# Circular pair selection with masked overlay copies, a float32r two-part one-hot lookup, and a sixth one-hot table

A Trainium2 kernel in raw Bass, reviewed for correctness before it was run.

## The reference

~~~python
import numpy as np
import jax
import jax.numpy as jnp
def _softmax(x, axis=-1):
    return jax.nn.softmax(x, axis=axis)
def _gelu(x):
    return jax.nn.gelu(x, approximate=True)
def _silu(x):
    return jax.nn.silu(x)
def _sigmoid(x):
    return jax.nn.sigmoid(x)
def _layernorm(x, axis=-1, eps=1e-05):
    m = jnp.mean(x, axis=axis, keepdims=True)
    v = jnp.var(x, axis=axis, keepdims=True)
    return (x - m) / jnp.sqrt(v + eps)
def _scatter_add(tgt, idx, src, axis=0):
    return tgt.at[idx].add(src)
def _segment_sum(src, seg, n):
    return jax.ops.segment_sum(src, seg, n)
kernel_name = 'mk_dlrm_tower_d1_rec_r8_937e51'
def setup_inputs(seed: int=0):
    np.random.seed(seed)
    _w = jnp.asarray
    def _rec_inputs():
        import jax
        import jax.numpy as jnp
        _tk = jax.random.key(seed)
        ids = jnp.stack([jax.random.randint(jax.random.fold_in(_tk, 200 + f), (512,), 0, v, jnp.int32) for f, v in enumerate([1250, 1000, 1250, 125000, 12500, 1250, 1000, 1000, 12500, 12500, 1000, 1250, 12500, 1000, 12500, 1000, 1000, 1250, 12500, 12500, 1250, 1000, 1000, 12500, 1000, 1000])], axis=1)
        tbl_0 = 0.05 * jax.random.normal(jax.random.fold_in(_tk, 500 + 0), (1250, 128), jnp.float32)
        tbl_1 = 0.05 * jax.random.normal(jax.random.fold_in(_tk, 500 + 1), (1000, 128), jnp.float32)
        tbl_2 = 0.05 * jax.random.normal(jax.random.fold_in(_tk, 500 + 2), (1250, 128), jnp.float32)
        tbl_3 = 0.05 * jax.random.normal(jax.random.fold_in(_tk, 500 + 3), (125000, 128), jnp.float32)
        tbl_4 = 0.05 * jax.random.normal(jax.random.fold_in(_tk, 500 + 4), (12500, 128), jnp.float32)
        tbl_5 = 0.05 * jax.random.normal(jax.random.fold_in(_tk, 500 + 5), (1250, 128), jnp.float32)
        tbl_6 = 0.05 * jax.random.normal(jax.random.fold_in(_tk, 500 + 6), (1000, 128), jnp.float32)
        tbl_7 = 0.05 * jax.random.normal(jax.random.fold_in(_tk, 500 + 7), (1000, 128), jnp.float32)
        tbl_8 = 0.05 * jax.random.normal(jax.random.fold_in(_tk, 500 + 8), (12500, 128), jnp.float32)
        tbl_9 = 0.05 * jax.random.normal(jax.random.fold_in(_tk, 500 + 9), (12500, 128), jnp.float32)
        tbl_10 = 0.05 * jax.random.normal(jax.random.fold_in(_tk, 500 + 10), (1000, 128), jnp.float32)
        tbl_11 = 0.05 * jax.random.normal(jax.random.fold_in(_tk, 500 + 11), (1250, 128), jnp.float32)
        tbl_12 = 0.05 * jax.random.normal(jax.random.fold_in(_tk, 500 + 12), (12500, 128), jnp.float32)
        tbl_13 = 0.05 * jax.random.normal(jax.random.fold_in(_tk, 500 + 13), (1000, 128), jnp.float32)
        tbl_14 = 0.05 * jax.random.normal(jax.random.fold_in(_tk, 500 + 14), (12500, 128), jnp.float32)
        tbl_15 = 0.05 * jax.random.normal(jax.random.fold_in(_tk, 500 + 15), (1000, 128), jnp.float32)
        tbl_16 = 0.05 * jax.random.normal(jax.random.fold_in(_tk, 500 + 16), (1000, 128), jnp.float32)
        tbl_17 = 0.05 * jax.random.normal(jax.random.fold_in(_tk, 500 + 17), (1250, 128), jnp.float32)
        tbl_18 = 0.05 * jax.random.normal(jax.random.fold_in(_tk, 500 + 18), (12500, 128), jnp.float32)
        tbl_19 = 0.05 * jax.random.normal(jax.random.fold_in(_tk, 500 + 19), (12500, 128), jnp.float32)
        tbl_20 = 0.05 * jax.random.normal(jax.random.fold_in(_tk, 500 + 20), (1250, 128), jnp.float32)
        tbl_21 = 0.05 * jax.random.normal(jax.random.fold_in(_tk, 500 + 21), (1000, 128), jnp.float32)
        tbl_22 = 0.05 * jax.random.normal(jax.random.fold_in(_tk, 500 + 22), (1000, 128), jnp.float32)
        tbl_23 = 0.05 * jax.random.normal(jax.random.fold_in(_tk, 500 + 23), (12500, 128), jnp.float32)
        tbl_24 = 0.05 * jax.random.normal(jax.random.fold_in(_tk, 500 + 24), (1000, 128), jnp.float32)
        tbl_25 = 0.05 * jax.random.normal(jax.random.fold_in(_tk, 500 + 25), (1000, 128), jnp.float32)
        _rk = jax.random.fold_in(_tk, 7)
        r_dense_features = -0.000520686 + 1.00062 * jax.random.normal(jax.random.fold_in(_rk, 101), (512, 128), jnp.float32)
        W_top1 = 0.0405887 * jax.random.normal(jax.random.fold_in(_tk, 801), (607, 512), jnp.float32)
        W_top2 = 0.0441942 * jax.random.normal(jax.random.fold_in(_tk, 802), (512, 256), jnp.float32)
        W_top3 = 0.0625 * jax.random.normal(jax.random.fold_in(_tk, 803), (256, 1), jnp.float32)
        b_top1 = jnp.zeros((512,), jnp.float32)
        b_top2 = jnp.zeros((256,), jnp.float32)
        return (r_dense_features, ids, tbl_0, tbl_1, tbl_2, tbl_3, tbl_4, tbl_5, tbl_6, tbl_7, tbl_8, tbl_9, tbl_10, tbl_11, tbl_12, tbl_13, tbl_14, tbl_15, tbl_16, tbl_17, tbl_18, tbl_19, tbl_20, tbl_21, tbl_22, tbl_23, tbl_24, tbl_25, W_top1, b_top1, W_top2, b_top2, W_top3)
    r_dense_features, ids, tbl_0, tbl_1, tbl_2, tbl_3, tbl_4, tbl_5, tbl_6, tbl_7, tbl_8, tbl_9, tbl_10, tbl_11, tbl_12, tbl_13, tbl_14, tbl_15, tbl_16, tbl_17, tbl_18, tbl_19, tbl_20, tbl_21, tbl_22, tbl_23, tbl_24, tbl_25, W_top1, b_top1, W_top2, b_top2, W_top3 = _rec_inputs()
    def _L0_rec_setup():
        import jax, jax.numpy as jnp
        import numpy as np
        NUM_SPARSE = 26
        EMBED_DIM = 128
        BATCH = 2048
        key = jax.random.key(seed)
        k1, k2 = jax.random.split(key)
        dense_features = jax.random.normal(k1, (BATCH, EMBED_DIM), dtype=jnp.float32)
        sparse_features = jax.random.normal(k2, (BATCH, NUM_SPARSE, EMBED_DIM), dtype=jnp.float32)
        return {'dense_features': dense_features, 'sparse_features': sparse_features}
    _L0_rec_all = _L0_rec_setup()
    _L0_rec_in = {k: v for k, v in _L0_rec_all.items() if k in ()}
    del _L0_rec_all
    return {'r_dense_features': r_dense_features, 'ids': ids, 'tbl_0': tbl_0, 'tbl_1': tbl_1, 'tbl_2': tbl_2, 'tbl_3': tbl_3, 'tbl_4': tbl_4, 'tbl_5': tbl_5, 'tbl_6': tbl_6, 'tbl_7': tbl_7, 'tbl_8': tbl_8, 'tbl_9': tbl_9, 'tbl_10': tbl_10, 'tbl_11': tbl_11, 'tbl_12': tbl_12, 'tbl_13': tbl_13, 'tbl_14': tbl_14, 'tbl_15': tbl_15, 'tbl_16': tbl_16, 'tbl_17': tbl_17, 'tbl_18': tbl_18, 'tbl_19': tbl_19, 'tbl_20': tbl_20, 'tbl_21': tbl_21, 'tbl_22': tbl_22, 'tbl_23': tbl_23, 'tbl_24': tbl_24, 'tbl_25': tbl_25, 'W_top1': W_top1, 'b_top1': b_top1, 'W_top2': W_top2, 'b_top2': b_top2, 'W_top3': W_top3}
def reference(r_dense_features, ids, tbl_0, tbl_1, tbl_2, tbl_3, tbl_4, tbl_5, tbl_6, tbl_7, tbl_8, tbl_9, tbl_10, tbl_11, tbl_12, tbl_13, tbl_14, tbl_15, tbl_16, tbl_17, tbl_18, tbl_19, tbl_20, tbl_21, tbl_22, tbl_23, tbl_24, tbl_25, W_top1, b_top1, W_top2, b_top2, W_top3):
    import jax
    import jax.numpy as jnp
    def _L0_rec_ref(dense_features, sparse_features):
        import jax, jax.numpy as jnp
        import numpy as np
        NUM_SPARSE = 26
        EMBED_DIM = 128
        BATCH = 2048
        F = NUM_SPARSE + 1
        combined = jnp.concatenate([dense_features[:, None, :], sparse_features], axis=1)
        interactions = jnp.einsum('bfd,bgd->bfg', combined, combined)
        iu, ju = jnp.triu_indices(F, k=1)
        interactions_flat = interactions[:, iu, ju]
        return jnp.concatenate([dense_features, interactions_flat], axis=1)
    e = jnp.stack([tbl_0[ids[:, 0]], tbl_1[ids[:, 1]], tbl_2[ids[:, 2]], tbl_3[ids[:, 3]], tbl_4[ids[:, 4]], tbl_5[ids[:, 5]], tbl_6[ids[:, 6]], tbl_7[ids[:, 7]], tbl_8[ids[:, 8]], tbl_9[ids[:, 9]], tbl_10[ids[:, 10]], tbl_11[ids[:, 11]], tbl_12[ids[:, 12]], tbl_13[ids[:, 13]], tbl_14[ids[:, 14]], tbl_15[ids[:, 15]], tbl_16[ids[:, 16]], tbl_17[ids[:, 17]], tbl_18[ids[:, 18]], tbl_19[ids[:, 19]], tbl_20[ids[:, 20]], tbl_21[ids[:, 21]], tbl_22[ids[:, 22]], tbl_23[ids[:, 23]], tbl_24[ids[:, 24]], tbl_25[ids[:, 25]]], axis=1)
    z = _L0_rec_ref(r_dense_features, e)
    z = z.reshape(z.shape[0], -1)
    h = jnp.concatenate([z, r_dense_features], axis=1)
    h = jnp.maximum(h @ W_top1 + b_top1, 0.0)
    h = jnp.maximum(h @ W_top2 + b_top2, 0.0)
    y = h @ W_top3
    return y
_drawn_inputs = setup_inputs
def setup_inputs(seed=0):
    import zlib
    import numpy as np
    out = dict(_drawn_inputs(seed))
    spreads = {'b_top1': (0.0, 0.1), 'b_top2': (0.0, 0.1)}
    factors = {}
    for name, (base, spread) in spreads.items():
        noise = np.random.default_rng([zlib.crc32(name.encode()), seed]).standard_normal(out[name].shape)
        drawn = base * np.exp(spread * noise) if base else spread * noise
        out[name] = jnp.asarray(drawn.astype(out[name].dtype))
    for name, factor in factors.items():
        out[name] = (out[name] * factor).astype(out[name].dtype)
    return out
~~~

## The kernel before

This version passed the check below.

~~~python
from contextlib import ExitStack
import numpy as np
import concourse.bass as bass
from concourse import mybir
ALU = mybir.AluOpType
ACT = mybir.ActivationFunctionType
F32 = mybir.dt.float32
BF16 = mybir.dt.bfloat16
I32 = mybir.dt.int32
U32 = mybir.dt.uint32
P = 128
BATCH, DIM, TABLES = 512, 128, 26
TILES = BATCH // P
FEATURES = TABLES + 1
H1, H2 = 512, 256
ROWS = [1250, 1000, 1250, 125000, 12500, 1250, 1000, 1000, 12500, 12500, 1000, 1250, 12500,
        1000, 12500, 1000, 1000, 1250, 12500, 12500, 1250, 1000, 1000, 12500, 1000, 1000]
ONEHOT = [1, 6, 7, 10, 13]
GATHERED = [t for t in range(TABLES) if t not in ONEHOT]
NOH, NG = len(ONEHOT), len(GATHERED)
CHUNKS = 8
OH_P = ROWS[ONEHOT[0]] // CHUNKS
PARTS = 3
SLOT_FEATURE = [0] + [1 + t for t in ONEHOT] + [1 + t for t in GATHERED]
SLOTS = 32
VECTORS = FEATURES - 1
QUADS = P // 4
HALF = QUADS // 2
BLOCKS = -(-VECTORS // 4)
GROUP = 4
GROUPS = [list(range(g, min(g + GROUP, NG))) for g in range(0, NG, GROUP)]
RING = 3
def block_partitions(r):
    return 32 * min(4, VECTORS - 4 * r)
def plan_steps():
    ahead = [("prep", i) for i in range(2)] + [("dense",)]
    waves = [("group", 0, g) for g in range(len(GROUPS))] + [("group", 1, g) for g in range(len(GROUPS))]
    mixed = []
    for i in range(NOH):
        mixed += [("onehot", i)]
        if i + 2 < NOH:
            mixed += [("prep", i + 2)]
        take = 1 if i == 0 else 2
        mixed += waves[:take]
        waves = waves[take:]
    steps = ahead + mixed
    for t in range(TILES):
        own = [w for w in waves if w[1] == t]
        waves = [w for w in waves if w[1] != t]
        nxt = [w for w in waves if w[1] == t + 1] if t + 1 < TILES else []
        steps += own + [("gram", t, 0)]
        if t:
            steps += [("turn", t - 1), ("layer2", t - 1)]
        steps += nxt[:2] + [("gram", t, 1)] + nxt[2:4] + [("layer1", t)]
        waves = [w for w in waves if w not in nxt[:4]]
        if t + 2 < TILES:
            waves += [("group", t + 2, g) for g in range(len(GROUPS))]
    return steps + [("turn", TILES - 1), ("layer2", TILES - 1)]
STEPS = plan_steps()
def plan_ring():
    number, emptied_by = {}, {}
    for s in STEPS:
        if s[0] in ("dense", "onehot", "group", "layer1", "turn"):
            number[s] = len(number)
            if s[0] == "group":
                emptied_by[s] = "vector" if s[2] % 2 else "scalar"
            else:
                emptied_by[s] = "vector" if s[0] == "layer1" else "scalar"
    return number, emptied_by
USE, EMPTIED_BY = plan_ring()
USES = sorted(USE, key=USE.get)
def emptied(engine, last_use):
    return sum(EMPTIED_BY[s] == engine for s in USES[:last_use + 1])
def build(nc, dense, ids_cols, ids_rows, tables, w_pairs, w_dense_a, w_dense_b, b1, w2, b2, w3, out):
    ctx = ExitStack()
    with ctx:
        def sb(name, shape, dt=F32):
            return ctx.enter_context(nc.sbuf_tensor(name, shape, dt))
        def sem(name):
            return ctx.enter_context(nc.semaphore(name))
        idx = sb("idx", [P, TILES * TABLES], I32)
        ids_bc = sb("ids_bc", [P, NOH, BATCH], I32)
        first_row = sb("first_row", [P, 1])
        ident = sb("ident", [P, P])
        dense_sb = sb("dense_sb", [P, TILES, DIM])
        gath = sb("gath", [P, 2, NG, DIM])
        xT = sb("xT", [P, BATCH, SLOTS])
        table = sb("table", [P, 2, CHUNKS * DIM])
        parts = sb("parts", [P, 2, PARTS, CHUNKS * DIM], BF16)
        offset = sb("offset", [P, 2, BATCH], BF16)
        onehot = sb("onehot", [P, 2, CHUNKS, BATCH], BF16)
        pairs = sb("pairs", [P, 2, BLOCKS, P])
        wp = sb("wp", [P, BLOCKS, H1])
        wd = sb("wd", [P, 3, H1])
        b1_bc = sb("b1_bc", [P, H1])
        w2_sb = sb("w2_sb", [P, H1 // P, H2])
        b2_bc = sb("b2_bc", [P, H2])
        w3_bc = sb("w3_bc", [P, H2])
        h1 = sb("h1", [P, H1])
        h1T = sb("h1T", [P, H1])
        h2 = sb("h2", [P, H2])
        h2w = sb("h2w", [P, H2])
        y = sb("y", [P, TILES])
        bank = [ctx.enter_context(nc.psum_tensor(f"bank{i}", [P, 512], F32)) for i in range(RING)]
        gram = ctx.enter_context(nc.psum_tensor("gram", [P, HALF, P], F32))
        h2_ps = ctx.enter_context(nc.psum_tensor("h2_ps", [P, H2], F32))
        idx_loaded = sem("idx_loaded")
        ids_loaded = [sem(f"ids_loaded{i}") for i in range(NOH)]
        table_loaded = [sem(f"table_loaded{i}") for i in range(NOH)]
        dense_loaded = sem("dense_loaded")
        wd_loaded = sem("wd_loaded")
        wp_loaded = sem("wp_loaded")
        b1_loaded = sem("b1_loaded")
        w2_loaded = sem("w2_loaded")
        b2_loaded = sem("b2_loaded")
        w3_loaded = sem("w3_loaded")
        rows_in = [[sem(f"rows_in{p}_{g}") for g in range(len(GROUPS))] for p in range(2)]
        ident_zeroed = sem("ident_zeroed")
        ident_ready = sem("ident_ready")
        first_row_ready = sem("first_row_ready")
        pads_zeroed = sem("pads_zeroed")
        wd_summed = sem("wd_summed")
        offset_ready = sem("offset_ready")
        onehots_ready = sem("onehots_ready")
        high_ready = sem("high_ready")
        rest_ready = sem("rest_ready")
        middle_ready = sem("middle_ready")
        parts_ready = sem("parts_ready")
        onehot_used = sem("onehot_used")
        bank_full = sem("bank_full")
        freed = {"scalar": sem("freed_by_scalar"), "vector": sem("freed_by_vector")}
        gram_full = sem("gram_full")
        pairs_out = {"scalar": sem("pairs_by_scalar"), "vector": sem("pairs_by_vector")}
        h2_full = sem("h2_full")
        h2_biased = sem("h2_biased")
        y_ready = sem("y_ready")
        y_stored = sem("y_stored")
        block = ctx.enter_context(nc.Block())
        @block.sync
        def _(sp):
            sp.dma_start(idx[:], ids_cols).then_inc(idx_loaded, 16)
            def load_table(i):
                if i >= 2:
                    sp.wait_ge(parts_ready, i - 1)
                sp.dma_start(table[0:OH_P, i % 2, :],
                             tables[ONEHOT[i]].rearrange("(p c) d -> p (c d)", c=CHUNKS)
                             ).then_inc(table_loaded[i], 16)
                sp.dma_start(ids_bc[0:OH_P, i, :], ids_rows[i:i + 1, :].broadcast_to([OH_P, BATCH])
                             ).then_inc(ids_loaded[i], 16)
            load_table(0)
            load_table(1)
            sp.dma_start(dense_sb[:], dense).then_inc(dense_loaded, 16)
            sp.dma_start(wd[:, 0, :], w_dense_a).then_inc(wd_loaded, 16)
            sp.dma_start(wd[:, 1, :], w_dense_b).then_inc(wd_loaded, 16)
            load_table(2)
            sp.dma_start(wp[:, 0:BLOCKS - 1, :], w_pairs[:, 0:BLOCKS - 1, :]).then_inc(wp_loaded, 16)
            last = block_partitions(BLOCKS - 1)
            sp.dma_start(wp[0:last, BLOCKS - 1, :], w_pairs[0:last, BLOCKS - 1, :]).then_inc(wp_loaded, 16)
            for i in range(3, NOH):
                load_table(i)
            sp.dma_start(b1_bc[:], b1.broadcast_to([P, H1])).then_inc(b1_loaded, 16)
            sp.dma_start(w2_sb[:], w2).then_inc(w2_loaded, 16)
            sp.dma_start(b2_bc[:], b2.broadcast_to([P, H2])).then_inc(b2_loaded, 16)
            sp.dma_start(w3_bc[:], w3.broadcast_to([P, H2])).then_inc(w3_loaded, 16)
            for t in range(TILES):
                sp.wait_ge(y_ready, t + 1)
                sp.dma_start(out[t * P:(t + 1) * P, :], y[:, t:t + 1]).then_inc(y_stored, 16)
            sp.wait_ge(y_stored, 16 * TILES)
        @block.gpsimd
        def _(pool):
            nc.gpsimd.memset(ident[:], 0.0).then_inc(ident_zeroed, 1)
            nc.gpsimd.iota(first_row[:], [[0, 1]], base=0, channel_multiplier=CHUNKS,
                           allow_small_or_imprecise_dtypes=True).then_inc(first_row_ready, 1)
            pool.wait_ge(ident_zeroed, 1)
            nc.gpsimd.affine_select(out=ident[:], in_=ident[:], compare_op=ALU.not_equal, fill=1.0, base=0,
                                    pattern=[[-1, P]], channel_multiplier=1).then_inc(ident_ready, 1)
            pool.wait_ge(idx_loaded, 16)
            for t in range(TILES):
                for g, group in enumerate(GROUPS):
                    if t >= 2:
                        pool.wait_ge(bank_full, USE[("group", t - 2, g)] + 1)
                    for s in group:
                        nc.gpsimd.indirect_dma_start(
                            gath[:, t % 2, s, :], None, tables[GATHERED[s]],
                            bass.IndirectOffsetOnAxis(
                                idx[:, t * TABLES + GATHERED[s]:t * TABLES + GATHERED[s] + 1].bitcast(U32), 0),
                        ).then_inc(rows_in[t % 2][g], 16)
        def copy_pairs(engine, copy, wait, s):
            _, t, half = s
            n = 2 * t + half
            wait(gram_full, n + 1)
            if t >= 2 and half == 0:
                wait(bank_full, USE[("layer1", t - 2)] + 1)
            for j in ((0, 1) if engine == "scalar" else (2, 3)):
                for k in range(4):
                    count = len(range(k, VECTORS, 4))
                    src = gram[32 * j:32 * j + 32, :, VECTORS * j + k:VECTORS * j + k + 4 * (count - 1) + 1:4]
                    b0 = 4 * HALF * half + j
                    dst = pairs[32 * k:32 * k + 32, t % 2, 0:count, b0:b0 + 4 * (HALF - 1) + 1:4]
                    last = copy(dst, src.rearrange("p q r -> p r q"))
            last.then_inc(pairs_out[engine], 1)
        def empty_bank(engine, copy, wait, s):
            src = bank[USE[s] % RING]
            wait(bank_full, USE[s] + 1)
            if s[0] == "dense":
                dst = xT[:, :, 0]
            elif s[0] == "onehot":
                dst = xT[:, :, 1 + s[1]]
            else:
                _, t, g = s
                s0, n = 1 + NOH + GROUPS[g][0], len(GROUPS[g])
                dst = xT[:, t * P:(t + 1) * P, s0:s0 + n].rearrange("p b s -> p s b")
                src = src[:, 0:n * P].rearrange("p (s b) -> p s b", s=n)
            copy(dst, src if s[0] == "group" else src[:]).then_inc(freed[engine], 1)
        @block.scalar
        def _(act):
            def copy(dst, src):
                return nc.scalar.copy(dst, src)
            for s in STEPS:
                if s[0] == "prep":
                    i = s[1]
                    act.wait_ge(table_loaded[i], 16)
                    if i >= 2:
                        act.wait_ge(onehot_used, i - 1)
                    nc.scalar.copy(parts[0:OH_P, i % 2, 0, :], table[0:OH_P, i % 2, :]).then_inc(high_ready, 1)
                    act.wait_ge(rest_ready, i + 1)
                    nc.scalar.copy(parts[0:OH_P, i % 2, 1, :], table[0:OH_P, i % 2, :]).then_inc(middle_ready, 1)
                elif s[0] == "turn":
                    t = s[1]
                    act.wait_ge(bank_full, USE[s] + 1)
                    if t:
                        act.wait_ge(h2_full, t)
                    nc.scalar.activation(h1T[:], bank[USE[s] % RING][:], ACT.Relu).then_inc(freed["scalar"], 1)
                elif s[0] == "gram":
                    copy_pairs("scalar", copy, act.wait_ge, s)
                elif s in USE and EMPTIED_BY[s] == "scalar":
                    empty_bank("scalar", copy, act.wait_ge, s)
        @block.vector
        def _(dve):
            def copy(dst, src):
                return nc.vector.tensor_copy(dst, src)
            nc.vector.memset(xT[:, :, FEATURES:SLOTS], 0.0).then_inc(pads_zeroed, 1)
            dve.wait_ge(first_row_ready, 1)
            for s in STEPS:
                if s[0] == "prep":
                    i = s[1]
                    b = i % 2
                    dve.wait_ge(ids_loaded[i], 16)
                    nc.vector.tensor_scalar(offset[0:OH_P, b, :], ids_bc[0:OH_P, i, :], first_row[0:OH_P, :],
                                            None, ALU.subtract).then_inc(offset_ready, 1)
                    dve.wait_ge(offset_ready, i + 1)
                    if i >= 2:
                        dve.wait_ge(onehot_used, i - 1)
                    for c in range(CHUNKS):
                        last = nc.vector.tensor_scalar(onehot[0:OH_P, b, c, :], offset[0:OH_P, b, :], float(c),
                                                       None, ALU.is_equal)
                    last.then_inc(onehots_ready, 1)
                    dve.wait_ge(high_ready, i + 1)
                    nc.vector.tensor_tensor(table[0:OH_P, b, :], table[0:OH_P, b, :], parts[0:OH_P, b, 0, :],
                                            ALU.subtract).then_inc(rest_ready, 1)
                    dve.wait_ge(middle_ready, i + 1)
                    nc.vector.tensor_tensor(parts[0:OH_P, b, 2, :], table[0:OH_P, b, :], parts[0:OH_P, b, 1, :],
                                            ALU.subtract).then_inc(parts_ready, 1)
                elif s[0] == "layer1":
                    dve.wait_ge(bank_full, USE[s] + 1)
                    if s[1] == 0:
                        dve.wait_ge(b1_loaded, 16)
                    else:
                        dve.wait_ge(bank_full, USE[("turn", s[1] - 1)] + 1)
                    nc.vector.tensor_tensor(h1[:], bank[USE[s] % RING][:], b1_bc[:], ALU.add
                                            ).then_inc(freed["vector"], 1)
                elif s[0] == "layer2":
                    t = s[1]
                    if t == 0:
                        dve.wait_ge(b2_loaded, 16)
                        dve.wait_ge(w3_loaded, 16)
                    dve.wait_ge(h2_full, t + 1)
                    if t:
                        dve.wait_ge(y_ready, t)
                    nc.vector.tensor_tensor(h2[:], h2_ps[:], b2_bc[:], ALU.add).then_inc(h2_biased, 1)
                    dve.wait_ge(h2_biased, t + 1)
                    nc.vector.scalar_tensor_tensor(out=h2w[:], in0=h2[:], scalar=0.0, in1=w3_bc[:], op0=ALU.max,
                                                   op1=ALU.mult, accum_out=y[:, t:t + 1]).then_inc(y_ready, 1)
                elif s[0] == "gram":
                    copy_pairs("vector", copy, dve.wait_ge, s)
                elif s in USE and EMPTIED_BY[s] == "vector":
                    empty_bank("vector", copy, dve.wait_ge, s)
                if s == ("dense",):
                    dve.wait_ge(wd_loaded, 32)
                    nc.vector.tensor_tensor(wd[:, 2, :], wd[:, 0, :], wd[:, 1, :], ALU.add).then_inc(wd_summed, 1)
        @block.tensor
        def _(pe):
            def wait_emptied(last_use):
                for engine in freed:
                    if emptied(engine, last_use):
                        pe.wait_ge(freed[engine], emptied(engine, last_use))
            pe.wait_ge(ident_ready, 1)
            for s in STEPS:
                if s in USE:
                    dst = bank[USE[s] % RING]
                    if USE[s] >= RING:
                        wait_emptied(USE[s] - RING)
                if s[0] == "dense":
                    pe.wait_ge(dense_loaded, 16)
                    for t in range(TILES):
                        last = nc.tensor.transpose(dst[:, t * P:(t + 1) * P], dense_sb[:, t, :], ident[:])
                    last.then_inc(bank_full, 1)
                elif s[0] == "onehot":
                    i = s[1]
                    pe.wait_ge(onehots_ready, i + 1)
                    pe.wait_ge(parts_ready, i + 1)
                    for c in range(CHUNKS):
                        for part in range(PARTS):
                            last = nc.tensor.matmul(dst[:], parts[0:OH_P, i % 2, part, c * DIM:(c + 1) * DIM],
                                                    onehot[0:OH_P, i % 2, c, :],
                                                    start=(c == 0 and part == 0),
                                                    stop=(c == CHUNKS - 1 and part == PARTS - 1))
                    last.then_inc(bank_full, 1)
                    pe.wait_ge(bank_full, USE[s] + 1)
                    pe.sem_inc(onehot_used, 1)
                elif s[0] == "group":
                    _, t, g = s
                    pe.wait_ge(rows_in[t % 2][g], 16 * len(GROUPS[g]) * (t // 2 + 1))
                    for n, slot in enumerate(GROUPS[g]):
                        last = nc.tensor.transpose(dst[:, n * P:(n + 1) * P], gath[:, t % 2, slot, :], ident[:])
                    last.then_inc(bank_full, 1)
                elif s[0] == "gram":
                    _, t, half = s
                    n = 2 * t + half
                    if n == 0:
                        pe.wait_ge(pads_zeroed, 1)
                    wait_emptied(max(USE[x] for x in USE if x[0] in ("dense", "onehot") or
                                     (x[0] == "group" and x[1] == t)))
                    if n:
                        for engine in pairs_out:
                            pe.wait_ge(pairs_out[engine], n)
                    for q in range(HALF):
                        b0 = t * P + 4 * (half * HALF + q)
                        quad = xT[:, b0:b0 + 4, :]
                        last = nc.tensor.matmul(gram[:, q, 0:4 * VECTORS], quad, quad[:, :, 1:FEATURES],
                                                start=True, stop=True)
                    last.then_inc(gram_full, 1)
                elif s[0] == "layer1":
                    t = s[1]
                    if t == 0:
                        pe.wait_ge(wd_summed, 1)
                        pe.wait_ge(wp_loaded, 32)
                    nc.tensor.matmul(dst[:], xT[:, t * P:(t + 1) * P, 0], wd[:, 2, :], start=True, stop=False)
                    for engine in pairs_out:
                        pe.wait_ge(pairs_out[engine], 2 * t + 2)
                    for r in range(BLOCKS):
                        k = block_partitions(r)
                        last = nc.tensor.matmul(dst[:], pairs[0:k, t % 2, r, :], wp[0:k, r, :],
                                                start=False, stop=(r == BLOCKS - 1))
                    last.then_inc(bank_full, 1)
                elif s[0] == "turn":
                    wait_emptied(USE[("layer1", s[1])])
                    for c in range(H1 // P):
                        last = nc.tensor.transpose(dst[:, c * P:(c + 1) * P], h1[:, c * P:(c + 1) * P], ident[:])
                    last.then_inc(bank_full, 1)
                elif s[0] == "layer2":
                    t = s[1]
                    if t == 0:
                        pe.wait_ge(w2_loaded, 16)
                    else:
                        pe.wait_ge(h2_biased, t)
                    wait_emptied(USE[("turn", t)])
                    for c in range(H1 // P):
                        last = nc.tensor.matmul(h2_ps[:], h1T[:, c * P:(c + 1) * P], w2_sb[:, c, :],
                                                start=(c == 0), stop=(c == H1 // P - 1))
                    last.then_inc(h2_full, 1)
def pair_rows():
    first = np.cumsum([0] + [FEATURES - 1 - f for f in range(FEATURES - 1)])
    rows = np.full((P, BLOCKS), -1)
    for v in range(VECTORS):
        for slot in range(v + 1):
            lo, hi = sorted((SLOT_FEATURE[slot], SLOT_FEATURE[v + 1]))
            rows[32 * (v % 4) + slot, v // 4] = DIM + first[lo] + hi - lo - 1
    return rows
def kernel(**inputs):
    import concourse.bacc as bacc
    from concourse.bass_utils import run_bass_kernel_spmd
    w1 = np.asarray(inputs["W_top1"])
    ids = np.asarray(inputs["ids"])
    rows = pair_rows()
    w_pairs = np.zeros((P, BLOCKS, H1), w1.dtype)
    w_pairs[rows >= 0] = w1[rows[rows >= 0]]
    arrays = {
        "dense": np.asarray(inputs["r_dense_features"]).reshape(TILES, P, DIM).transpose(1, 0, 2),
        "ids_cols": ids.reshape(TILES, P, TABLES).transpose(1, 0, 2).reshape(P, TILES * TABLES),
        "ids_rows": ids.T[ONEHOT],
        **{f"tbl_{t}": np.asarray(inputs[f"tbl_{t}"]) for t in range(TABLES)},
        "w_pairs": w_pairs,
        "w_dense_a": w1[:DIM],
        "w_dense_b": w1[-DIM:],
        "b1": np.asarray(inputs["b_top1"]).reshape(1, H1),
        "w2": np.asarray(inputs["W_top2"]).reshape(H1 // P, P, H2).transpose(1, 0, 2),
        "b2": np.asarray(inputs["b_top2"]).reshape(1, H2),
        "w3": np.asarray(inputs["W_top3"]).reshape(1, H2),
    }
    arrays = {f"in_{k}": np.ascontiguousarray(v) for k, v in arrays.items()}
    nc = bacc.Bacc("TRN2", target_bir_lowering=False, num_devices=1)
    aps = {k[3:]: nc.dram_tensor(k, v.shape, mybir.dt.from_np(v.dtype), kind="ExternalInput").ap()
           for k, v in arrays.items()}
    out = nc.dram_tensor("out", (BATCH, 1), F32, kind="ExternalOutput").ap()
    build(nc, aps["dense"], aps["ids_cols"], aps["ids_rows"], [aps[f"tbl_{t}"] for t in range(TABLES)],
          aps["w_pairs"], aps["w_dense_a"], aps["w_dense_b"], aps["b1"], aps["w2"], aps["b2"], aps["w3"], out)
    return run_bass_kernel_spmd(nc, [arrays], core_ids=[0]).results[0]["out"]
~~~

## The change

The change shrinks the pair matrix from 26 vectors per sample to 14. It uses the circular structure of the 27 features: each block column takes a base column from the Gram matrix, and a mask overlays a second column on the rows where that one supplies the pair. ScalarE copies the base, and VectorE overlays it with `copy_predicated`, so layer 1 needs four weight blocks instead of seven. The one-hot lookup moves from three bf16 parts to two float32r parts, and a sixth 1000-row table joins it, with `ids_bc` reduced to two slots.

~~~diff
--- before.py
+++ after.py
@@ -4,9 +4,9 @@
 from concourse import mybir
 ALU = mybir.AluOpType
 ACT = mybir.ActivationFunctionType
 F32 = mybir.dt.float32
-BF16 = mybir.dt.bfloat16
+F32R = mybir.dt.float32r
 I32 = mybir.dt.int32
 U32 = mybir.dt.uint32
 P = 128
 BATCH, DIM, TABLES = 512, 128, 26
@@ -14,17 +14,18 @@
 FEATURES = TABLES + 1
 H1, H2 = 512, 256
 ROWS = [1250, 1000, 1250, 125000, 12500, 1250, 1000, 1000, 12500, 12500, 1000, 1250, 12500,
         1000, 12500, 1000, 1000, 1250, 12500, 12500, 1250, 1000, 1000, 12500, 1000, 1000]
-ONEHOT = [1, 6, 7, 10, 13]
+ONEHOT = [1, 6, 7, 10, 13, 15]
 GATHERED = [t for t in range(TABLES) if t not in ONEHOT]
 NOH, NG = len(ONEHOT), len(GATHERED)
 CHUNKS = 8
 OH_P = ROWS[ONEHOT[0]] // CHUNKS
-PARTS = 3
+PARTS = 2
 SLOT_FEATURE = [0] + [1 + t for t in ONEHOT] + [1 + t for t in GATHERED]
 SLOTS = 32
-VECTORS = FEATURES - 1
+REACH = FEATURES // 2
+VECTORS = REACH + 1
 QUADS = P // 4
 HALF = QUADS // 2
 BLOCKS = -(-VECTORS // 4)
 GROUP = 4
@@ -78,18 +79,19 @@
             return ctx.enter_context(nc.sbuf_tensor(name, shape, dt))
         def sem(name):
             return ctx.enter_context(nc.semaphore(name))
         idx = sb("idx", [P, TILES * TABLES], I32)
-        ids_bc = sb("ids_bc", [P, NOH, BATCH], I32)
+        ids_bc = sb("ids_bc", [P, 2, BATCH], I32)
         first_row = sb("first_row", [P, 1])
         ident = sb("ident", [P, P])
         dense_sb = sb("dense_sb", [P, TILES, DIM])
         gath = sb("gath", [P, 2, NG, DIM])
         xT = sb("xT", [P, BATCH, SLOTS])
         table = sb("table", [P, 2, CHUNKS * DIM])
-        parts = sb("parts", [P, 2, PARTS, CHUNKS * DIM], BF16)
-        offset = sb("offset", [P, 2, BATCH], BF16)
-        onehot = sb("onehot", [P, 2, CHUNKS, BATCH], BF16)
+        parts = sb("parts", [P, 2, PARTS, CHUNKS * DIM], F32R)
+        offset = sb("offset", [P, 2, BATCH])
+        onehot = sb("onehot", [P, 2, CHUNKS, BATCH], F32R)
+        overlaid = sb("overlaid", [P, REACH], I32)
         pairs = sb("pairs", [P, 2, BLOCKS, P])
         wp = sb("wp", [P, BLOCKS, H1])
         wd = sb("wd", [P, 3, H1])
         b1_bc = sb("b1_bc", [P, H1])
@@ -122,16 +124,17 @@
         wd_summed = sem("wd_summed")
         offset_ready = sem("offset_ready")
         onehots_ready = sem("onehots_ready")
         high_ready = sem("high_ready")
-        rest_ready = sem("rest_ready")
-        middle_ready = sem("middle_ready")
         parts_ready = sem("parts_ready")
         onehot_used = sem("onehot_used")
         bank_full = sem("bank_full")
         freed = {"scalar": sem("freed_by_scalar"), "vector": sem("freed_by_vector")}
         gram_full = sem("gram_full")
-        pairs_out = {"scalar": sem("pairs_by_scalar"), "vector": sem("pairs_by_vector")}
+        base_copied = sem("base_copied")
+        mask_filled = sem("mask_filled")
+        mask_ready = sem("mask_ready")
+        pairs_ready = sem("pairs_ready")
         h2_full = sem("h2_full")
         h2_biased = sem("h2_biased")
         y_ready = sem("y_ready")
         y_stored = sem("y_stored")
@@ -141,12 +144,13 @@
             sp.dma_start(idx[:], ids_cols).then_inc(idx_loaded, 16)
             def load_table(i):
                 if i >= 2:
                     sp.wait_ge(parts_ready, i - 1)
+                    sp.wait_ge(offset_ready, i - 1)
                 sp.dma_start(table[0:OH_P, i % 2, :],
                              tables[ONEHOT[i]].rearrange("(p c) d -> p (c d)", c=CHUNKS)
                              ).then_inc(table_loaded[i], 16)
-                sp.dma_start(ids_bc[0:OH_P, i, :], ids_rows[i:i + 1, :].broadcast_to([OH_P, BATCH])
+                sp.dma_start(ids_bc[0:OH_P, i % 2, :], ids_rows[i:i + 1, :].broadcast_to([OH_P, BATCH])
                              ).then_inc(ids_loaded[i], 16)
             load_table(0)
             load_table(1)
             sp.dma_start(dense_sb[:], dense).then_inc(dense_loaded, 16)
@@ -173,8 +177,19 @@
                            allow_small_or_imprecise_dtypes=True).then_inc(first_row_ready, 1)
             pool.wait_ge(ident_zeroed, 1)
             nc.gpsimd.affine_select(out=ident[:], in_=ident[:], compare_op=ALU.not_equal, fill=1.0, base=0,
                                     pattern=[[-1, P]], channel_multiplier=1).then_inc(ident_ready, 1)
+            for j in range(4):
+                mask = overlaid[32 * j:32 * j + 32, :]
+                nc.gpsimd.memset(mask, 1).then_inc(mask_filled, 1)
+                pool.wait_ge(mask_filled, 3 * j + 1)
+                nc.gpsimd.affine_select(out=mask, in_=mask, compare_op=ALU.is_gt, fill=0.0, base=0,
+                                        pattern=[[-1, REACH]], channel_multiplier=1).then_inc(mask_filled, 1)
+                pool.wait_ge(mask_filled, 3 * j + 2)
+                nc.gpsimd.affine_select(out=mask, in_=mask, compare_op=ALU.is_ge, fill=0.0, base=REACH,
+                                        pattern=[[1, REACH]], channel_multiplier=-1).then_inc(mask_filled, 1)
+                pool.wait_ge(mask_filled, 3 * j + 3)
+                pool.sem_inc(mask_ready, 1)
             pool.wait_ge(idx_loaded, 16)
             for t in range(TILES):
                 for g, group in enumerate(GROUPS):
                     if t >= 2:
@@ -184,22 +199,25 @@
                             gath[:, t % 2, s, :], None, tables[GATHERED[s]],
                             bass.IndirectOffsetOnAxis(
                                 idx[:, t * TABLES + GATHERED[s]:t * TABLES + GATHERED[s] + 1].bitcast(U32), 0),
                         ).then_inc(rows_in[t % 2][g], 16)
-        def copy_pairs(engine, copy, wait, s):
+        def pair_blocks(s):
             _, t, half = s
-            n = 2 * t + half
-            wait(gram_full, n + 1)
-            if t >= 2 and half == 0:
-                wait(bank_full, USE[("layer1", t - 2)] + 1)
-            for j in ((0, 1) if engine == "scalar" else (2, 3)):
+            for j in range(4):
                 for k in range(4):
-                    count = len(range(k, VECTORS, 4))
-                    src = gram[32 * j:32 * j + 32, :, VECTORS * j + k:VECTORS * j + k + 4 * (count - 1) + 1:4]
+                    base = list(range(k, VECTORS, 4))
+                    over = list(range(k, REACH, 4))
                     b0 = 4 * HALF * half + j
-                    dst = pairs[32 * k:32 * k + 32, t % 2, 0:count, b0:b0 + 4 * (HALF - 1) + 1:4]
-                    last = copy(dst, src.rearrange("p q r -> p r q"))
-            last.then_inc(pairs_out[engine], 1)
+                    at = slice(b0, b0 + 4 * (HALF - 1) + 1, 4)
+                    def columns(vectors, shift):
+                        c = FEATURES * j + vectors[0] + shift
+                        return gram[32 * j:32 * j + 32, :, c:c + 4 * (len(vectors) - 1) + 1:4
+                                    ].rearrange("p q r -> p r q")
+                    dst = pairs[32 * k:32 * k + 32, t % 2, :, :]
+                    mask = overlaid[32 * j:32 * j + 32, k:over[-1] + 1:4].unsqueeze(2).broadcast_to(
+                        [32, len(over), HALF])
+                    yield (dst[:, 0:len(base), at], columns(base, REACH),
+                           dst[:, 0:len(over), at], columns(over, 0), mask)
         def empty_bank(engine, copy, wait, s):
             src = bank[USE[s] % RING]
             wait(bank_full, USE[s] + 1)
             if s[0] == "dense":
@@ -222,18 +240,21 @@
                     act.wait_ge(table_loaded[i], 16)
                     if i >= 2:
                         act.wait_ge(onehot_used, i - 1)
                     nc.scalar.copy(parts[0:OH_P, i % 2, 0, :], table[0:OH_P, i % 2, :]).then_inc(high_ready, 1)
-                    act.wait_ge(rest_ready, i + 1)
-                    nc.scalar.copy(parts[0:OH_P, i % 2, 1, :], table[0:OH_P, i % 2, :]).then_inc(middle_ready, 1)
                 elif s[0] == "turn":
                     t = s[1]
                     act.wait_ge(bank_full, USE[s] + 1)
                     if t:
                         act.wait_ge(h2_full, t)
                     nc.scalar.activation(h1T[:], bank[USE[s] % RING][:], ACT.Relu).then_inc(freed["scalar"], 1)
                 elif s[0] == "gram":
-                    copy_pairs("scalar", copy, act.wait_ge, s)
+                    _, t, half = s
+                    act.wait_ge(gram_full, 2 * t + half + 1)
+                    if t >= 2 and half == 0:
+                        act.wait_ge(bank_full, USE[("layer1", t - 2)] + 1)
+                    for n, (dst, src, *_) in enumerate(pair_blocks(s)):
+                        nc.scalar.copy(dst, src).then_inc(base_copied, 1)
                 elif s in USE and EMPTIED_BY[s] == "scalar":
                     empty_bank("scalar", copy, act.wait_ge, s)
         @block.vector
         def _(dve):
@@ -245,9 +266,9 @@
                 if s[0] == "prep":
                     i = s[1]
                     b = i % 2
                     dve.wait_ge(ids_loaded[i], 16)
-                    nc.vector.tensor_scalar(offset[0:OH_P, b, :], ids_bc[0:OH_P, i, :], first_row[0:OH_P, :],
+                    nc.vector.tensor_scalar(offset[0:OH_P, b, :], ids_bc[0:OH_P, i % 2, :], first_row[0:OH_P, :],
                                             None, ALU.subtract).then_inc(offset_ready, 1)
                     dve.wait_ge(offset_ready, i + 1)
                     if i >= 2:
                         dve.wait_ge(onehot_used, i - 1)
@@ -255,13 +276,11 @@
                         last = nc.vector.tensor_scalar(onehot[0:OH_P, b, c, :], offset[0:OH_P, b, :], float(c),
                                                        None, ALU.is_equal)
                     last.then_inc(onehots_ready, 1)
                     dve.wait_ge(high_ready, i + 1)
-                    nc.vector.tensor_tensor(table[0:OH_P, b, :], table[0:OH_P, b, :], parts[0:OH_P, b, 0, :],
-                                            ALU.subtract).then_inc(rest_ready, 1)
-                    dve.wait_ge(middle_ready, i + 1)
-                    nc.vector.tensor_tensor(parts[0:OH_P, b, 2, :], table[0:OH_P, b, :], parts[0:OH_P, b, 1, :],
-                                            ALU.subtract).then_inc(parts_ready, 1)
+                    nc.vector.tensor_tensor(parts[0:OH_P, b, 1, :], table[0:OH_P, b, :],
+                                            parts[0:OH_P, b, 0, :].bitcast(F32), ALU.subtract
+                                            ).then_inc(parts_ready, 1)
                 elif s[0] == "layer1":
                     dve.wait_ge(bank_full, USE[s] + 1)
                     if s[1] == 0:
                         dve.wait_ge(b1_loaded, 16)
@@ -281,9 +300,15 @@
                     dve.wait_ge(h2_biased, t + 1)
                     nc.vector.scalar_tensor_tensor(out=h2w[:], in0=h2[:], scalar=0.0, in1=w3_bc[:], op0=ALU.max,
                                                    op1=ALU.mult, accum_out=y[:, t:t + 1]).then_inc(y_ready, 1)
                 elif s[0] == "gram":
-                    copy_pairs("vector", copy, dve.wait_ge, s)
+                    _, t, half = s
+                    if s == ("gram", 0, 0):
+                        dve.wait_ge(mask_ready, 4)
+                    for n, (_, _, dst, src, mask) in enumerate(pair_blocks(s)):
+                        dve.wait_ge(base_copied, 16 * (2 * t + half) + n + 1)
+                        last = nc.vector.copy_predicated(dst, mask, src)
+                    last.then_inc(pairs_ready, 1)
                 elif s in USE and EMPTIED_BY[s] == "vector":
                     empty_bank("vector", copy, dve.wait_ge, s)
                 if s == ("dense",):
                     dve.wait_ge(wd_loaded, 32)
@@ -331,24 +356,22 @@
                         pe.wait_ge(pads_zeroed, 1)
                     wait_emptied(max(USE[x] for x in USE if x[0] in ("dense", "onehot") or
                                      (x[0] == "group" and x[1] == t)))
                     if n:
-                        for engine in pairs_out:
-                            pe.wait_ge(pairs_out[engine], n)
+                        pe.wait_ge(pairs_ready, n)
                     for q in range(HALF):
                         b0 = t * P + 4 * (half * HALF + q)
                         quad = xT[:, b0:b0 + 4, :]
-                        last = nc.tensor.matmul(gram[:, q, 0:4 * VECTORS], quad, quad[:, :, 1:FEATURES],
+                        last = nc.tensor.matmul(gram[:, q, 0:4 * FEATURES], quad, quad[:, :, 0:FEATURES],
                                                 start=True, stop=True)
                     last.then_inc(gram_full, 1)
                 elif s[0] == "layer1":
                     t = s[1]
                     if t == 0:
                         pe.wait_ge(wd_summed, 1)
                         pe.wait_ge(wp_loaded, 32)
                     nc.tensor.matmul(dst[:], xT[:, t * P:(t + 1) * P, 0], wd[:, 2, :], start=True, stop=False)
-                    for engine in pairs_out:
-                        pe.wait_ge(pairs_out[engine], 2 * t + 2)
+                    pe.wait_ge(pairs_ready, 2 * t + 2)
                     for r in range(BLOCKS):
                         k = block_partitions(r)
                         last = nc.tensor.matmul(dst[:], pairs[0:k, t % 2, r, :], wp[0:k, r, :],
                                                 start=False, stop=(r == BLOCKS - 1))
@@ -371,12 +394,15 @@
                     last.then_inc(h2_full, 1)
 def pair_rows():
     first = np.cumsum([0] + [FEATURES - 1 - f for f in range(FEATURES - 1)])
     rows = np.full((P, BLOCKS), -1)
-    for v in range(VECTORS):
-        for slot in range(v + 1):
-            lo, hi = sorted((SLOT_FEATURE[slot], SLOT_FEATURE[v + 1]))
-            rows[32 * (v % 4) + slot, v // 4] = DIM + first[lo] + hi - lo - 1
+    for m in range(VECTORS):
+        for slot in range(FEATURES):
+            column = m if m < slot <= m + REACH and m < REACH else m + REACH
+            if (slot - column) % FEATURES in range(1, REACH + 1):
+                lo, hi = sorted((SLOT_FEATURE[slot], SLOT_FEATURE[column]))
+                rows[32 * (m % 4) + slot, m // 4] = DIM + first[lo] + hi - lo - 1
+    assert sorted(rows[rows >= 0]) == list(range(DIM, DIM + FEATURES * REACH))
     return rows
 def kernel(**inputs):
     import concourse.bacc as bacc
     from concourse.bass_utils import run_bass_kernel_spmd
~~~

## The check

The check is the build for the chip, then a run in the instruction-level simulator with its race detector on. The run must end, and the outputs must be finite and agree with the reference within bounds. The ways it can end:

A. it passes
B. a data race: two accesses to the same memory (SBUF, PSUM or DRAM) that nothing orders, a PSUM bank conflict among them
C. a semaphore race: a wait that different increments can meet, or an increment or clear that is not ordered with a wait and can change what the wait sees
D. deadlock or hang: instructions wait on each other for ever, whether the build finds the cycle, the simulator stops, or the run times out
E. NaN or inf turns up in an output or on the way
F. wrong values: finite, but they differ from the reference by more than the check allows
G. a read of memory that was never written or still holds another tile's data, or an access out of bounds
H. the build refuses the kernel: no space, an operand or instruction that the hardware rules do not allow, or a check of the builder such as low-precision accumulation
I. the chip stops the program with an error

## The review, before the run

**Gram PSUM, the riskiest place.** `gram` is [128, 16, 128] fp32, which is four banks. Every block from `pair_blocks` reads all sixteen `q`, so every block touches all four banks in quadrant `j`.

Before, ScalarE took `j` 0 and 1 and VectorE took 2 and 3, so the two engines never met in a quadrant. Now both walk all sixteen blocks, with `j` outer and `k` inner.

ScalarE runs `nc.scalar.copy(dst, src).then_inc(base_copied, 1)` back to back with no wait between blocks. VectorE starts block n after `dve.wait_ge(base_copied, 16 * (2 * t + half) + n + 1)`. That orders VectorE n after ScalarE n, but nothing orders VectorE n against ScalarE n+1.

Take n = 0. VectorE reads `gram[0:32, :, 0:13:4]` while ScalarE, in block 1, reads `gram[0:32, :, 14:27:4]`. These are the same four banks and the same quadrant 0, unordered. Three of every four successive blocks share a quadrant, and ScalarE may run further ahead still.

The columns are disjoint and both accesses are reads, so no bytes race. The Trainium skill's PSUM page, however, counts ScalarE-read against VectorE-read on one bank and quadrant as a collision, disjoint columns included. The open question is whether the detector counts read against read. The earlier version gives no evidence, because it kept the quadrants apart.

**Gram write after read.** PE waits `pairs_ready >= n`. VectorE's last block waited for all sixteen base copies, so both readers are finished. Safe.

**`pairs`.** Base then overlay on the same elements is ordered by `base_copied`. Blocks with different `j` interleave at step 4 and are disjoint. The old code interleaved the same way and passed. Reuse at t >= 2 is guarded by ScalarE's wait on layer1 t-2, and VectorE follows ScalarE. Layer 1 waits `pairs_ready >= 2t+2`.

**Indices.** The highest base column is 27·3+26 = 107, inside the 108 written. Base lengths are 4, 4, 3, 3 and overlay lengths 4, 3, 3, 3, so the overlay stays inside written data. Block 3 uses 64 partitions, namely m = 12 and 13.

**Pair map.** The mask is m < slot <= m+13 for m in 0..12, the same test as in `pair_rows`. The overlay gives 169 pairs, base columns 13..25 give 169, and column 26 gives 13. The total is 351, and the assertion checks it. Leftover entries such as slot = m are finite and meet zero weights. Pad slots are zeroed.

**Mask build.** `mask_filled` reaches 3j+1, 3j+2 and 3j+3 with a wait after each. `mask_ready` reaches 4 before the first overlay. This assumes that `affine_select` numbers partitions from the start of its operand. It also assumes that int32 is accepted there and as a predicate.

**`copy_predicated` operands.** There is one SBUF input (the mask) and one PSUM input, both in quadrant j. Neither the SBUF start-partition rule nor the one-PSUM-input rule is broken.

**One-hot path.** `ids_bc` slot reuse waits `offset_ready >= i-1`. `table` reuse waits `parts_ready >= i-1`, which follows ScalarE's read through `high_ready`. Both parts wait for `onehot_used` before overwriting. Table 15 has 1000 rows, so 125 partitions of 8 fit.

**Numerics.** All float32r operands are written as float32r. The high part plus the rounded remainder keeps error small, and 0 and 1 are exact.

**Steps.** There are now five groups of four. All ten groups for t = 0 and 1 are placed before the first gram, and later ones are still emitted once. Every wait points to an earlier step, or to an upstream engine in the same step, so no cycle appears.

**Space.** SBUF sums to about 183 KiB per partition. PSUM is 3+4+1 = 8 banks.

The least trusted place is the simultaneous reading of `gram` by ScalarE and VectorE in one quadrant.

A 0.34, B 0.51, C 0.01, D 0.02, E 0.01, F 0.04, G 0.01, H 0.05, I 0.01

Forecast: B

## The result

The version failed with a data race.

~~~text
PsumBankConflict: PSUM bank conflict (core 0): DVE READ(gram) and the earlier Activation READ(gram) both use PSUM bank 3, partitions 0-31, and nothing orders them: the earlier instruction is Activation instruction #23 and engine DVE is only synchronized with Activation instructions through #20. Two engines may not access one 2048-byte PSUM bank within the same 32-partition quadrant at the same time, reads included and whether or not their bytes overlap (here partitions 0-31 on Activation and 0-31 on DVE): the bank is one single-ported RAM per partition and the hardware does not arbitrate. On trn2 the NEFF runs to completion and NRT reports TRAINIUM_NC_ERROR_TYPE_PSUM_COLLISION (NRT_EXEC_COMPLETED_WITH_ERR, code 1004), a colliding read can return corrupted data and a colliding Activation or DVE write is mostly dropped; measured for every pairing of a PE write, an Activation read or write and a DVE read or write in one block, clean across quadrants and across banks. Order the two with a semaphore wait, or put them on different banks. (neuron-cc's scheduler fences such pairs, in a pass concourse does not run; Tile serializes the accesses to each PSUM bank.)
Prior Instruction I-426 : ACT TensorCopy out=[dt.float32@pairs_set+98304:[[1024, 32], [128, 3], [4, 16]]] in=[dt.float32@gram_set+16:[[2048, 32], [4, 3], [128, 16]]]  update:S[base_copied]++1
Current Instruction I-681 : DVE CopyPredicated wait:S[base_copied]>=1 out=[dt.float32@pairs_set:[[1024, 32], [128, 4], [4, 16]]] in=[dt.int32@overlaid_set:[[13, 32], [4, 4], [0, 16]], dt.float32@gram_set:[[2048, 32], [4, 4], [128, 16]]] 
~~~

## The repair

A later version passed the same check. Against the failing version:

~~~diff
--- before.py
+++ after.py
@@ -253,7 +253,9 @@
                     if t >= 2 and half == 0:
                         act.wait_ge(bank_full, USE[("layer1", t - 2)] + 1)
                     for n, (dst, src, *_) in enumerate(pair_blocks(s)):
-                        nc.scalar.copy(dst, src).then_inc(base_copied, 1)
+                        last = nc.scalar.copy(dst, src)
+                        if n % 4 == 3:
+                            last.then_inc(base_copied, 1)
                 elif s in USE and EMPTIED_BY[s] == "scalar":
                     empty_bank("scalar", copy, act.wait_ge, s)
         @block.vector
@@ -305,7 +307,8 @@
                     if s == ("gram", 0, 0):
                         dve.wait_ge(mask_ready, 4)
                     for n, (_, _, dst, src, mask) in enumerate(pair_blocks(s)):
-                        dve.wait_ge(base_copied, 16 * (2 * t + half) + n + 1)
+                        if n % 4 == 0:
+                            dve.wait_ge(base_copied, 4 * (2 * t + half) + n // 4 + 1)
                         last = nc.vector.copy_predicated(dst, mask, src)
                     last.then_inc(pairs_ready, 1)
                 elif s in USE and EMPTIED_BY[s] == "vector":
~~~

## Which parts matter

Each of these was run through the same check:

- only the part of the repair at lines 256 to 256 (from `nc.scalar.copy(dst, src).then_inc(base_copied, 1)`) of the failing version: deadlocked ("DeadlockException: Deadlock detected! / simulate(): machine quiescent with 64 timeline(s) still parked — deadlock: /   core 0 I-1201: parked on DeviceAcquire { device: Engine { engine: PE, component: WAIT_STAGE }, role: OTHER, parts: DeviceParts { mask: 65535, mode: 0 } }")
- only the part of the repair at lines 308 to 308 (from `dve.wait_ge(base_copied, 16 * (2 * t + half) + n + 1)`) of the failing version: failed with a data race, as before

## Why

The fault lies in the hand-off from ScalarE to VectorE over `gram`. ScalarE issues sixteen base copies per gram step, each as `nc.scalar.copy(dst, src).then_inc(base_copied, 1)`, with no wait between them. VectorE starts overlay n after `dve.wait_ge(base_copied, 16 * (2 * t + half) + n + 1)`. That makes overlay n follow base copy n, and leaves it unordered against base copies n+1 and later of the same gram step.

`pair_blocks` walks `for j in range(4):` outside `for k in range(4):`, so blocks 0 to 3 all read `gram[0:32, ...]`. Each read takes every `q`, so it spans all four banks of `gram`. Until ScalarE leaves quadrant j, both engines can read the same banks in the same quadrant. The version before gave `j` 0 and 1 to ScalarE and 2 and 3 to VectorE, so the engines never shared a quadrant.

The offsets in the message identify the two blocks, counted in elements.

- The VectorE instruction writes at `pairs_set` and reads `gram_set`, both with offset 0, and carries `wait:S[base_copied]>=1`. That wait value and those offsets are j = 0, k = 0 of `("gram", 0, 0)`, block 0.
- The ScalarE instruction writes at `pairs_set+98304`. A row of `pairs` is 2·4·128 = 1024 elements, and 32·3·1024 = 98304, so k = 3. It reads from `gram_set+16`, and 3 + `REACH` = 16, so it is block 3 of quadrant 0.

VectorE is known to be behind Activation #20 and the conflict is with #23. A gap of three fits block 0 against block 3. If banks follow declaration order, the three `bank` tensors take 0 to 2 and bank 3 is the first bank of `gram`.

The repair changes both ends of the count. ScalarE increments only after the last copy of a quadrant, `if n % 4 == 3:`. VectorE waits only on entering a quadrant, for `4 * (2 * t + half) + n // 4 + 1`. Over eight gram steps there are 32 increments, and the last wait is 4·7 + 3 + 1 = 32.

VectorE is now in quadrant j only when ScalarE has finished it and moved on. ScalarE cannot come back for the next gram step, because it waits on `gram_full`, and PE first waits on `pairs_ready`. The two engines' accesses are therefore really ordered, so this is a cure and not a silenced check.

The part runs show that both ends are needed.

- **Increment line alone: deadlock.** In code order, VectorE's overlays of `("gram", 0, 0)` come first. With five groups of four, all ten groups of tiles 0 and 1 are placed earlier, so `("gram", 0, 1)` follows at once. ScalarE raises `base_copied` to 4 in the first gram step, and VectorE at n = 4 wants 5. PE's `pe.wait_ge(pairs_ready, n)` for `("gram", 0, 1)` needs VectorE's last overlay of the earlier step. ScalarE's next copies need `gram_full` at 2 from PE. So VectorE waits for ScalarE, ScalarE for PE, and PE for VectorE. The printed line names only a PE wait stage, and which instruction I-1201 is cannot be told from it.
- **Wait line alone: a data race again.** ScalarE still counts every copy, so `base_copied >= 1` still means block 0 only. Overlays 1 to 3 also lose their order behind their own base copies in `pairs`.

That second run's message is not printed, so it is not settled which pair was reported. Nor is it shown why the first message names block 3 and not block 1. The float32r lookup, the sixth table, the mask build and the pair map are untouched by the repair and passed with it.

## On a chip

It would do harm on a chip if the two reads overlap in time: the Trainium skill's PSUM page reports that a ScalarE read and a VectorE read in one bank and quadrant raised the collision error in every execute measured, disjoint columns included, and mostly returned wrong data. The tool message gives the same rule, and says that a colliding read can return corrupted data. This kernel itself was not run on a chip.

## The review in hindsight

The review forecast B and named the cause. The deciding step was "nothing orders VectorE n against ScalarE n+1", joined to the finding that every block spans all four banks of quadrant `j`. It also saw that the earlier version had kept the engines in separate quadrants.

It worked the example with block 1 and added that "ScalarE may run further ahead still". The tool reported block 3 of the same quadrant, which that sentence covers.

The one weakness is the hedge. It called it an "open question" whether the detector counts read against read and left 0.34 on a pass, although the PSUM rule it cited includes reads against reads and disjoint columns, and the check lists a PSUM bank conflict among the data races. Its other findings, such as the pair map and the space count, were not contradicted by the run of the repaired version.

## What to carry to other kernels

When work on a PSUM tensor changes from a split by partition range to a pipeline in which two engines pass over the same blocks, check order per bank and 32-partition quadrant, reads included. A wait that puts the consumer behind block n does not keep it clear of the producer's block n+1 in the same quadrant, so hand over whole quadrants or whole banks, and check too that the producer cannot return to one before the consumer has left it. When the grain of such a hand-off changes, change the increments and the wait values together: here one half alone deadlocked and the other half alone still raced.
